# Rescheduling the first pass of a four-layer graph-network kernel, moving the narrow layers' low split part to the vector engine, and folding the ELU offset into a later copy

A Trainium2 kernel in raw Bass, reviewed for correctness before it was run.

## The reference

~~~python
import numpy as np
import jax
import jax.numpy as jnp
def _softmax(x, axis=-1):
    return jax.nn.softmax(x, axis=axis)
def _gelu(x):
    return jax.nn.gelu(x, approximate=True)
def _silu(x):
    return jax.nn.silu(x)
def _sigmoid(x):
    return jax.nn.sigmoid(x)
def _layernorm(x, axis=-1, eps=1e-05):
    m = jnp.mean(x, axis=axis, keepdims=True)
    v = jnp.var(x, axis=axis, keepdims=True)
    return (x - m) / jnp.sqrt(v + eps)
def _scatter_add(tgt, idx, src, axis=0):
    return tgt.at[idx].add(src)
def _segment_sum(src, seg, n):
    return jax.ops.segment_sum(src, seg, n)
kernel_name = 'mk_adj_preln_d4_adj_r2_b9b0d0'
def setup_inputs(seed: int=0):
    np.random.seed(seed)
    _w = jnp.asarray
    def _rec_inputs():
        import jax
        import jax.numpy as jnp
        _gk = jax.random.key(seed)
        x = -0.0005207 + 1.001 * jax.random.normal(jax.random.fold_in(_gk, 1), (8, 1024, 128), jnp.float32)
        _w = (1.0 + jnp.arange(1024, dtype=jnp.float32)) ** (-0.5)
        _w = _w / _w.mean()
        _pij = jnp.clip(0.0078125 * _w[:, None] * _w[None, :], 0.0, 1.0)
        _a = jax.random.uniform(jax.random.fold_in(_gk, 2), (8, 1024, 1024)) < _pij
        adj = _a.astype(jnp.int32)
        return (x, adj)
    x, adj = _rec_inputs()
    def _L0_gnn_setup():
        import jax, jax.numpy as jnp
        import numpy as np
        B, N, DIN, H, D = (16, 512, 128, 4, 32)
        NEG = -9000000000000000.0
        key = jax.random.key(seed)
        k1, k2, k3, k4 = jax.random.split(key, 4)
        x = jax.random.normal(k1, (B, N, DIN), jnp.float32)
        adj = jax.random.randint(k2, (B, N, N), 0, 2, jnp.int32)
        W = jax.random.normal(k3, (DIN, H * D), jnp.float32) * np.float32(1.0 / np.sqrt(DIN))
        b = jnp.zeros((H * D,), jnp.float32)
        a = jax.random.normal(k4, (2 * D, 1), jnp.float32) * np.float32(0.1)
        return {'x': x, 'adj': adj, 'W': W, 'b': b, 'a': a}
    _L0_gnn_all = _L0_gnn_setup()
    _L0_gnn_in = {k: v for k, v in _L0_gnn_all.items() if k in ('W', 'b', 'a')}
    del _L0_gnn_all
    def _L1_gnn_setup():
        import jax, jax.numpy as jnp
        import numpy as np
        BN_EPS = 0.001
        NEG_INF = -1e+30
        def _masked_row_softmax(adjT):
            mask = adjT != 0
            logits = jnp.where(mask, adjT, NEG_INF)
            p = jax.nn.softmax(logits, axis=-1)
            return jnp.where(mask, p, 0.0)
        def _batch_norm(x, gamma, beta):
            mean = jnp.mean(x, axis=(0, 1), keepdims=True)
            var = jnp.var(x, axis=(0, 1), keepdims=True)
            return (x - mean) * jax.lax.rsqrt(var + BN_EPS) * gamma + beta
        key = jax.random.key(seed)
        ks = jax.random.split(key, 4)
        B, N, F = (1, 4096, 128)
        C0, C1 = (128, 128)
        features = jax.random.normal(ks[0], (B, N, F), dtype=jnp.float32)
        adj = jax.random.randint(ks[1], (B, N, N), 0, 2, dtype=jnp.int32)
        kernel_1 = jax.random.normal(ks[2], (F, C0), dtype=jnp.float32) * (1.0 / np.sqrt(F))
        kernel_2 = jax.random.normal(ks[3], (C0, C1), dtype=jnp.float32) * (1.0 / np.sqrt(C0))
        return {'features': features, 'adj': adj, 'kernel_1': kernel_1, 'bias_1': jnp.zeros((C0,), jnp.float32), 'gamma_1': jnp.ones((C0,), jnp.float32), 'beta_1': jnp.zeros((C0,), jnp.float32), 'kernel_2': kernel_2, 'bias_2': jnp.zeros((C1,), jnp.float32), 'gamma_2': jnp.ones((C1,), jnp.float32), 'beta_2': jnp.zeros((C1,), jnp.float32)}
    _L1_gnn_all = _L1_gnn_setup()
    _L1_gnn_in = {k: v for k, v in _L1_gnn_all.items() if k in ('kernel_1', 'bias_1', 'gamma_1', 'beta_1', 'kernel_2', 'bias_2', 'gamma_2', 'beta_2')}
    del _L1_gnn_all
    def _L2_gnn_setup():
        import jax, jax.numpy as jnp
        import numpy as np
        ALPHA = 0.2
        NEG = -9000000000000000.0
        key = jax.random.key(seed)
        ks = jax.random.split(key, 6)
        B, N, F, H, D = (16, 256, 128, 8, 32)
        x = jax.random.normal(ks[0], (B, N, F), dtype=jnp.float32)
        adj = jax.random.randint(ks[1], (B, N, N), 0, 2, dtype=jnp.int32)
        W1 = jax.random.normal(ks[2], (H, F, D), dtype=jnp.float32) * (1.414 * (6.0 / (F + D)) ** 0.5)
        a1 = jax.random.normal(ks[3], (H, 2 * D), dtype=jnp.float32) * 0.2
        W2 = jax.random.normal(ks[4], (H * D, F), dtype=jnp.float32) * (1.414 * (6.0 / (H * D + F)) ** 0.5)
        a2 = jax.random.normal(ks[5], (2 * F,), dtype=jnp.float32) * 0.2
        return {'x': x, 'adj': adj, 'W1': W1, 'a1': a1, 'W2': W2, 'a2': a2}
    _L2_gnn_all = _L2_gnn_setup()
    _L2_gnn_in = {k: v for k, v in _L2_gnn_all.items() if k in ('W1', 'a1', 'W2', 'a2')}
    del _L2_gnn_all
    def _L3_gnn_setup():
        import jax, jax.numpy as jnp
        import numpy as np
        ALPHA = 0.2
        NEG_INF = -1000000000.0
        key = jax.random.key(seed)
        k1, k2, k3, k4 = jax.random.split(key, 4)
        B, N, F_in, F_out = (4, 2048, 128, 128)
        h = jax.random.normal(k1, (B, N, F_in), dtype=jnp.float32)
        adj = jax.random.randint(k2, (B, N, N), 0, 2, dtype=jnp.int32)
        limW = np.sqrt(6.0 / (F_in + F_out))
        W = jax.random.uniform(k3, (F_in, F_out), jnp.float32, -limW, limW)
        lima = np.sqrt(6.0 / (2 * F_out + 1))
        a = jax.random.uniform(k4, (2 * F_out,), jnp.float32, -lima, lima)
        return {'h': h, 'adj': adj, 'W': W, 'a': a}
    _L3_gnn_all = _L3_gnn_setup()
    _L3_gnn_in = {k: v for k, v in _L3_gnn_all.items() if k in ('W', 'a')}
    del _L3_gnn_all
    return {'x': x, 'adj': adj, 'L0_gnn_W': _L0_gnn_in['W'], 'L0_gnn_b': _L0_gnn_in['b'], 'L0_gnn_a': _L0_gnn_in['a'], 'L1_gnn_kernel_1': _L1_gnn_in['kernel_1'], 'L1_gnn_bias_1': _L1_gnn_in['bias_1'], 'L1_gnn_gamma_1': _L1_gnn_in['gamma_1'], 'L1_gnn_beta_1': _L1_gnn_in['beta_1'], 'L1_gnn_kernel_2': _L1_gnn_in['kernel_2'], 'L1_gnn_bias_2': _L1_gnn_in['bias_2'], 'L1_gnn_gamma_2': _L1_gnn_in['gamma_2'], 'L1_gnn_beta_2': _L1_gnn_in['beta_2'], 'L2_gnn_W1': _L2_gnn_in['W1'], 'L2_gnn_a1': _L2_gnn_in['a1'], 'L2_gnn_W2': _L2_gnn_in['W2'], 'L2_gnn_a2': _L2_gnn_in['a2'], 'L3_gnn_W': _L3_gnn_in['W'], 'L3_gnn_a': _L3_gnn_in['a']}
def reference(x, adj, L0_gnn_W, L0_gnn_b, L0_gnn_a, L1_gnn_kernel_1, L1_gnn_bias_1, L1_gnn_gamma_1, L1_gnn_beta_1, L1_gnn_kernel_2, L1_gnn_bias_2, L1_gnn_gamma_2, L1_gnn_beta_2, L2_gnn_W1, L2_gnn_a1, L2_gnn_W2, L2_gnn_a2, L3_gnn_W, L3_gnn_a):
    import jax
    import jax.numpy as jnp
    def _L0_gnn_ref(x, adj, W, b, a):
        import jax, jax.numpy as jnp
        import numpy as np
        B, N, DIN, H, D = (16, 512, 128, 4, 32)
        NEG = -9000000000000000.0
        Bb, Nn, _ = x.shape
        h = (x @ W + b).reshape(Bb, Nn, H, D)
        a_i, a_j = (a[:D, 0], a[D:, 0])
        e_i = jnp.einsum('bnhd,d->bnh', h, a_i)
        e_j = jnp.einsum('bnhd,d->bnh', h, a_j)
        e = e_i[:, :, None, :] + e_j[:, None, :, :]
        e = jnp.where(e > 0, e, 0.2 * e)
        e = jnp.where(adj[..., None] > 0, e, NEG)
        attn = jax.nn.softmax(e, axis=2)
        out = jnp.einsum('bijh,bjhd->bihd', attn, h)
        return out.reshape(Bb, Nn, H * D)
    def _L1_gnn_ref(features, adj, kernel_1, bias_1, gamma_1, beta_1, kernel_2, bias_2, gamma_2, beta_2):
        import jax, jax.numpy as jnp
        import numpy as np
        BN_EPS = 0.001
        NEG_INF = -1e+30
        def _masked_row_softmax(adjT):
            mask = adjT != 0
            logits = jnp.where(mask, adjT, NEG_INF)
            p = jax.nn.softmax(logits, axis=-1)
            return jnp.where(mask, p, 0.0)
        def _batch_norm(x, gamma, beta):
            mean = jnp.mean(x, axis=(0, 1), keepdims=True)
            var = jnp.var(x, axis=(0, 1), keepdims=True)
            return (x - mean) * jax.lax.rsqrt(var + BN_EPS) * gamma + beta
        adjT = jnp.transpose(adj.astype(jnp.float32), (0, 2, 1))
        w = _masked_row_softmax(adjT)
        region = jnp.matmul(w, features)
        region = jnp.matmul(region, kernel_1) + bias_1
        region = _batch_norm(region, gamma_1, beta_1)
        people = jnp.matmul(jnp.transpose(w, (0, 2, 1)), region)
        people = jnp.matmul(people, kernel_2) + bias_2
        people = _batch_norm(people, gamma_2, beta_2)
        return people
    def _L2_gnn_ref(x, adj, W1, a1, W2, a2):
        import jax, jax.numpy as jnp
        import numpy as np
        ALPHA = 0.2
        NEG = -9000000000000000.0
        mask = adj > 0
        h = jnp.einsum('bnf,hfd->bhnd', x, W1)
        D = h.shape[-1]
        f1 = jnp.einsum('bhnd,hd->bhn', h, a1[:, :D])
        f2 = jnp.einsum('bhnd,hd->bhn', h, a1[:, D:])
        e = jax.nn.leaky_relu(f1[..., :, None] + f2[..., None, :], ALPHA)
        e = jnp.where(mask[:, None, :, :], e, NEG)
        att = jax.nn.softmax(e, axis=-1)
        hp = jnp.einsum('bhij,bhjd->bhid', att, h)
        hp = jax.nn.elu(hp)
        B, H, N, Dh = hp.shape
        xc = hp.transpose(0, 2, 1, 3).reshape(B, N, H * Dh)
        h2 = jnp.einsum('bnk,kc->bnc', xc, W2)
        C = h2.shape[-1]
        g1 = jnp.einsum('bnc,c->bn', h2, a2[:C])
        g2 = jnp.einsum('bnc,c->bn', h2, a2[C:])
        e2 = jax.nn.leaky_relu(g1[:, :, None] + g2[:, None, :], ALPHA)
        e2 = jnp.where(mask, e2, NEG)
        att2 = jax.nn.softmax(e2, axis=-1)
        hp2 = jnp.einsum('bij,bjc->bic', att2, h2)
        return jax.nn.elu(hp2) + x
    def _L3_gnn_ref(h, adj, W, a):
        import jax, jax.numpy as jnp
        import numpy as np
        ALPHA = 0.2
        NEG_INF = -1000000000.0
        F_out = W.shape[1]
        Wh = jnp.einsum('bnf,fo->bno', h, W)
        a_i, a_j = (a[:F_out], a[F_out:])
        si = Wh @ a_i
        sj = Wh @ a_j
        e = si[:, :, None] + sj[:, None, :]
        e = jnp.where(e > 0, e, ALPHA * e)
        e = jnp.where(adj > 0, e, NEG_INF)
        attention = jax.nn.softmax(e, axis=-1)
        h_prime = jnp.einsum('bij,bjo->bio', attention, Wh)
        return jax.nn.elu(h_prime)
    h = jnp.maximum(_layernorm(x, axis=-1), 0.0)
    x = x + _L0_gnn_ref(h, adj, L0_gnn_W, L0_gnn_b, L0_gnn_a)
    h = jnp.maximum(_layernorm(x, axis=-1), 0.0)
    x = x + _L1_gnn_ref(h, adj, L1_gnn_kernel_1, L1_gnn_bias_1, L1_gnn_gamma_1, L1_gnn_beta_1, L1_gnn_kernel_2, L1_gnn_bias_2, L1_gnn_gamma_2, L1_gnn_beta_2)
    h = jnp.maximum(_layernorm(x, axis=-1), 0.0)
    x = x + _L2_gnn_ref(h, adj, L2_gnn_W1, L2_gnn_a1, L2_gnn_W2, L2_gnn_a2)
    h = jnp.maximum(_layernorm(x, axis=-1), 0.0)
    x = x + _L3_gnn_ref(h, adj, L3_gnn_W, L3_gnn_a)
    return x
_drawn_inputs = setup_inputs
def setup_inputs(seed=0):
    import zlib
    import numpy as np
    out = dict(_drawn_inputs(seed))
    spreads = {'L0_gnn_b': (0.0, 0.1),
     'L1_gnn_bias_1': (0.0, 0.8),
     'L1_gnn_gamma_1': (1.0, 0.2),
     'L1_gnn_beta_1': (0.0, 0.1),
     'L1_gnn_bias_2': (0.0, 0.8),
     'L1_gnn_gamma_2': (1.0, 0.2),
     'L1_gnn_beta_2': (0.0, 0.1)}
    factors = {'L3_gnn_a': 3.032}
    for name, (base, spread) in spreads.items():
        noise = np.random.default_rng([zlib.crc32(name.encode()), seed]).standard_normal(out[name].shape)
        drawn = base * np.exp(spread * noise) if base else spread * noise
        out[name] = jnp.asarray(drawn.astype(out[name].dtype))
    for name, factor in factors.items():
        out[name] = (out[name] * factor).astype(out[name].dtype)
    return out
~~~

## The kernel before

This version passed the check below.

Parts that the change does not touch are left out, as marked.

~~~python
from contextlib import ExitStack
import concourse.bass as bass
from concourse import mybir
ALU = mybir.AluOpType
ACT = mybir.ActivationFunctionType
AX = mybir.AxisListType
F32 = mybir.dt.float32
BF16 = mybir.dt.bfloat16
I32 = mybir.dt.int32
U8 = mybir.dt.uint8
P = 128
BANK = 512
LN_EPS = 1e-5
BN_EPS = 1e-3
SLOPE = 0.2
LIFT = 60.0
BIG = float(2 ** 60)
NT = 8
NG = 4
def gnn_stack(nc, x, adj, L0_W, L0_b, L0_a, k1, bias1, gamma1, beta1, k2, bias2, gamma2, beta2,
              W1, a1, W2, a2, L3_W, L3_a, out):
    B, N, F = x.shape
    NTL = N // P
    HALVES = N // BANK
    EDGES = [0, 3, 6, 8]
    assert F == P and NTL == 8 and HALVES == 2
    HB = B // 2
# ... lines 28 to 38 left out
    TA = (0, 1, 3, 4, 6, 7)
    LA = Layer("l0", 4, L0_W.shape[1] // 4, 1, TA)
    LB = Layer("l2a", W1.shape[0], W1.shape[2], 1, TA)
    LC = Layer("l2b", 1, W2.shape[1], W2.shape[0] // P, ())
    LD = Layer("l3", 1, L3_W.shape[1], 1, ())
    LAYERS = [LA, LB, LC, LD]
    HM, HWM = LB.H, LB.H * LB.W
    GC = 3 * P
    NGR = len(EDGES) - 1
    U0 = 3 * NGR * NTL
    SUMS = {"M0": range(0, 4), "M1": range(4, NTL)}
    NS = 3
    ORDER_A = (("T0", 0), ("PC", -1), ("M1", 0), ("S1", 0), ("K0", 0), ("T1", 0), ("X0", 1), ("S2", 0), ("K1", 0),
               ("T2", 0), ("X1", 1), ("S3", 0), ("K2", 0), ("T3", 0),
               ("nA", 1), ("K3", 0), ("nF", 0), ("PA", 0), ("Pz", -1), ("XT", 1), ("nB", 1), ("PB", 0), ("nC", 1),
               ("Xz", 1), ("PG", 0), ("nD", 1), ("nE", 1), ("S0", 1), ("M0", 1))
    ORDER_B = (("Bl", 1), ("Ba", 1), ("Bg", 0))
    ORDER_C = (("T0", 0), ("CA", -1), ("CB", -1), ("M1", 0), ("S1", 0), ("K0", 0), ("T1", 0), ("CC", -1), ("S2", 0),
               ("K1", 0), ("T2", 0), ("CD", -1), ("S3", 0), ("K2", 0), ("T3", 0), ("CE", -1), ("S4", 0), ("K3", 0),
               ("T4", 0), ("C0", -1), ("S5", 0), ("K4", 0), ("T5", 0), ("C1", -1), ("S6", 0), ("K5", 0), ("T6", 0),
               ("C2", -1), ("S7", 0), ("T7", 0), ("CF", -1), ("nX", 0), ("nL", 1), ("DA", -1), ("K6", 0), ("DB", -1),
               ("K7", 0), ("nA", 1), ("DC", -1), ("DD", -1), ("nN", 1), ("nF", 0), ("DE", -1), ("D0", -1), ("nB", 1),
               ("D1", -1), ("nC", 1), ("D2", -1), ("nD", 1), ("nE", 1), ("ML", 1), ("DF", -1), ("S0", 1), ("M0", 1))
    def walk(eng, order, piece):
        def iteration(b):
# ... lines 64 to 77 left out
    x1_dram = nc.dram_tensor("x1_scratch", (B, P, NTL, F), F32, kind="Internal").ap()
    y1_dram = nc.dram_tensor("y1_scratch", (B, P, N), F32, kind="Internal").ap()
    y2_dram = nc.dram_tensor("y2_scratch", (B, P, N), F32, kind="Internal").ap()
    mask_dram = nc.dram_tensor("mask_scratch", (B, P, NTL, N), BF16, kind="Internal").ap()
    f1_dram = {L: nc.dram_tensor(f"f1_{L.name}", (B, L.H, N), F32, kind="Internal").ap() for L in LAYERS}
    with ExitStack() as ctx:
        def sb(name, shape, dt=F32):
            return ctx.enter_context(nc.sbuf_tensor(name, shape, dt))
        def sem(name):
            return ctx.enter_context(nc.semaphore(name))
        maskbuf = sb("maskbuf", [P, 2, NTL, N], BF16)
        tu = sb("tu", [P, NTL, N], BF16)
        TG = sb("TG", [P, NT + NG, N], BF16)
        T, G = TG[:, 0:NT], TG[:, NT:NT + NG]
# ... lines 92 to 104 left out
        TW = twf[:, 0:NTL * GC].rearrange("p (s n) -> p s n", n=GC)
        UW = twf[:, NTL * GC:2 * NTL * GC].rearrange("p (s n) -> p s n", n=GC)
# ... lines 107 to 127 left out
        ps = ctx.enter_context(nc.psum_tensor("ps", [P, 8, BANK], F32))
# ... lines 129 to 145 left out
        SN = Stream("N", 0, LB.H, hf=hfN, o=oN, u=uN, Xp=XpN, xr=xrN, xn=xnN)
        SW = Stream("W", 4, 1, hf=hfW, o=oW, u=uW, Xp=XpW, xr=xrW, xn=xnW)
        for L in LAYERS:
            L.S = SW if L.wide else SN
        atmp = uW[:, 0:512]
        abc = {LA: scratch[:, 1024:1088], LB: scratch[:, 0:512], LC: scratch[:, 512:768], LD: scratch[:, 768:1024]}
        q = {n: sem(n) for n in (
            "w_in", "sp_waits", "cst", "wprod", "wred", "adj_in0", "adj_in1", "adj_in2", "adj_cvt", "mT_ps", "mT",
            "mask_out", "mask_in", "deg0", "deg", "x_in", "x1", "x1_out",
            "hi", "r1", "mid", "lo", "reg_ps", "reg",
            "regT_ps", "regT", "y1_ps", "y1", "y1s", "y1_out", "bag0", "bpow0", "bs0", "bt0", "bag1", "bpow1", "bs1",
            "bt1", "y1_in", "z", "G_ps", "Gf", "y2_ps", "y2", "y2s", "y2_out",
            "y2_in", "x1_in", "yn", "ynT_ps", "x2", "emp", "empW", "l2a", "xsum", "x3", "out_x", "out")}
        block = ctx.enter_context(nc.Block())
        def hinT_of(L):
            if L.wide:
                return XpW[:, 0:2 * L.K * N].bitcast(F32)
            return scratch[:, L.H * L.W * NTL:][:, 0:N] if L is LA else scratch[:, 0:N]
        def frow_of(L):
            return uW[:, 0:N] if L.wide else hfN[:, L.H * L.W * NTL:][:, 0:N] if L is LA else scratch[:, N:2 * N]
        def ms_view(L):
            return scratch[:, 0:NTL * L.H * L.W].rearrange("p (t h w) -> p t h w", h=L.H, w=L.W)
        def hf_view(L):
            return L.S.t["hf"][:, 0:NTL * L.H * L.W].rearrange("p (t h w) -> p t h w", h=L.H, w=L.W)
        def o_view(L):
            return L.S.t["o"][:, 0:NTL * L.HD].rearrange("p (t h d) -> p t h d", h=L.H, d=L.D)
        def xp_view(L):
            return L.S.t["Xp"][:, 0:NTL * 6 * L.H * L.W].rearrange("p (t k h c w) -> p t k h c w", k=3, h=L.H, c=2,
                                                                 w=L.W)
        def xt_view(L, t):
            n = 2 * L.H * L.W
            return L.S.t["xr"][:, t * n:(t + 1) * n].rearrange("p (h c w) -> p h c w", c=2, w=L.W)
# ... lines 178 to 188 left out
        def _(sp):
# ... lines 190 to 253 left out
            def piece_c(name, b, par):
                if name == "nL":
                    wait(q["xsum"], b + 1)
                    sp.dma_start(xnN[:, :, :].rearrange("p t f -> p (t f)"), y2_dram[b]).then_inc(q["y2_in"], 16)
                    sp.dma_start(xcN[:, :, :], x1_dram[b]).then_inc(q["x1_in"], 16)
                elif name == "nC":
                    store_f_rows(LB, b)
# ... lines 261 to 269 left out
                elif name == "DF":
                    wait(q["x3"], b + 3)
                    sp.dma_start(out_t[b], xcW[:, :, :]).then_inc(q["out"], 16)
            walk(sp, ORDER_A, piece_a)
# ... lines 274 to 280 left out
        def pool_rstd(pool, S, turn):
            s, t = S.s, S.t
            pool.wait_ge(s["moments"], turn * NTL + NTL)
            nc.gpsimd.tensor_tensor(t["vpe"][:, :], t["mv"][:, :, 1], lneps[:, :], ALU.add).then_inc(s["nmr1"], 1)
            nc.gpsimd.tensor_scalar(t["nm"][:, :], t["mv"][:, :, 0], -1.0, None, ALU.mult).then_inc(s["nmr1"], 1)
            pool.wait_ge(s["nmr1"], turn * 2 + 2)
            nc.gpsimd.tensor_tensor(t["rstd"][:, :], t["vpe"][:, :], mhalf[:, :], ALU.pow).then_inc(s["pow"], 1)
            pool.wait_ge(s["pow"], turn + 1)
            nc.gpsimd.tensor_tensor(t["nmr"][:, :], t["nm"][:, :], t["rstd"][:, :], ALU.mult).then_inc(s["rstd"], 1)
        def pool_parts(pool, b, L):
            s = L.S.s
            for t in range(NTL):
                pool.wait_ge(s["xhi"], L.turn(b) * NTL + (t + 1))
                nc.gpsimd.tensor_tensor(xt_view(L, t), xt_view(L, t), xp_view(L)[:, t, 0], ALU.subtract)\
                    .then_inc(s["xr"], 1)
            for t in range(NTL):
                pool.wait_ge(s["xmid"], L.turn(b) * NTL + (t + 1))
                nc.gpsimd.tensor_tensor(xp_view(L)[:, t, 2], xt_view(L, t), xp_view(L)[:, t, 1],
                                        ALU.subtract).then_inc(s["xlo"], 1)
        def pool_complement(pool, b, par, L, g):
            s = L.S.s
            n = (EDGES[g + 1] - EDGES[g]) * P
            for jt in range(NTL):
                at = L.turn(b) * (NGR * NTL) + (g * NTL + jt + 1)
                pool.wait_ge(s["t"], at + NGR * NTL)
                pool.wait_ge(s["t_used"], at)
                nc.gpsimd.tensor_tensor(UW[:, jt, 0:n], mask_of(L, par)[:, jt, EDGES[g] * P:EDGES[g + 1] * P],
                                        TW[:, jt, 0:n], ALU.subtract).then_inc(s["u"], 1)
        @block.gpsimd
        def _(pool):
            pool.memset(identF[:, :], 0.0).then_inc(q["cst"], 1)
            pool.memset(ones[:, :], 1.0).then_inc(q["cst"], 1)
            pool.memset(cmean[:, :], 1.0 / N).then_inc(q["cst"], 1)
            pool.memset(mhalf[:, :], -0.5).then_inc(q["cst"], 1)
            pool.memset(lneps[:, :], LN_EPS).then_inc(q["cst"], 1)
            pool.memset(cols[:, 6:7], LIFT).then_inc(q["cst"], 1)
            pool.wait_ge(q["cst"], 6)
            pool.affine_select(out=identF[:, :], in_=identF[:, :], compare_op=ALU.not_equal, fill=1.0, base=0,
                               pattern=[[-1, P]], channel_multiplier=1).then_inc(q["cst"], 1)
            pool.wait_ge(q["cst"], 7)
            pool.tensor_copy(identB[:, :], identF[:, :]).then_inc(q["cst"], 1)
            def piece_a(name, b, par):
                if name == "nA":
                    pool_rstd(pool, SN, norm_turn(LA, b))
                elif name == "nD":
                    pool_parts(pool, b, LA)
                elif name == "PA":
                    pool_rstd(pool, SW, norm_turn(None, b))
            def piece_c(name, b, par):
# ... lines 330 to 342 left out
                pool.tensor_tensor(bsc[:, n, 1:2], bsc[:, n, 0:1], mhalf[:, 0:1], ALU.pow)\
                    .then_inc(q[f"bpow{n}"], 1)
            walk(pool, ORDER_C, piece_c)
        def act_b(act, b, L):
            s, bank = L.S.s, L.S.bank
            for k in range(L.K):
                for h in range(HALVES):
                    n = k * HALVES + h
                    act.wait_ge(s["hT_ps"], hT_before(L, b) + (n + 1))
                    nc.scalar.activation(hinT_of(L)[:, n * BANK:(n + 1) * BANK], ps[:, hT_bank(L, n), :],
                                         ACT.Copy if L is LC else ACT.Relu).then_inc(s["hinT"], 1)
        def hT_before(L, b):
            return HALVES * L.turn(b) if not L.wide else b * (HALVES * (LC.K + LD.K)) + (HALVES * LC.K if L is LD else 0)
        def hT_bank(L, n):
            return 4 + n if L.wide else 2 + n
        def act_c(act, b, L):
            s, t, H2 = L.S.s, L.S.t, 2 * L.H
            fb = 4 if L.wide else 2
            act.wait_ge(s["frow_ps"], HALVES * L.turn(b) + HALVES)
            nc.scalar.activation(frow_of(L)[0:H2, :].rearrange("p (a n) -> p a n", a=2), ps[0:H2, fb:fb + 2, :],
                                 ACT.Copy).then_inc(s["frow"], 1)
            act.wait_ge(s["mean_ps"], L.turn(b) + 1)
            nc.scalar.activation(t["meanb"][:, 0:L.H * L.W], ps[:, L.S.bank + (2 if L.wide else 0), 0:L.H * L.W],
                                 ACT.Copy).then_inc(s["mean"], 1)
            act.wait_ge(s["g2"], L.turn(b) + 1)
            nc.scalar.activation(t["bb"][:, 0, 0:L.H, :], t["g2"][:, 0:L.H, :], ACT.Exp, bias=cols[:, 6:7])\
# ... lines 369 to 372 left out
            nc.scalar.activation(t["crow"][:, 0:L.H, :], t["cpos"][:, 0:L.H, :], ACT.Exp, scale=SLOPE - 1.0,
                                 bias=cols[:, 6:7]).then_inc(s["expo"], 1)
        def act_d(act, b, L):
            s = L.S.s
            for t in range(NTL):
                act.wait_ge(s["xf"], L.turn(b) * NTL + (t + 1))
                nc.scalar.activation(xp_view(L)[:, t, 0], xt_view(L, t), ACT.Copy).then_inc(s["xhi"], 1)
        def act_e(act, b, L):
            s = L.S.s
            for t in range(NTL):
                act.wait_ge(s["xr"], L.turn(b) * NTL + (t + 1))
                nc.scalar.activation(xp_view(L)[:, t, 1], xt_view(L, t), ACT.Copy).then_inc(s["xmid"], 1)
        def act_sums(act, b, L, tiles):
            s = L.S.s
            act.wait_ge(s["frow_out"], L.turn(b) * 16 + 16)
            for it in tiles:
                act.wait_ge(s["ms_ps"], L.turn(b) * NTL + (it + 1))
                nc.scalar.activation(ms_view(L)[:, it], ps[:, it % 2, 0:L.H * L.W].rearrange(
                    "p (h w) -> p h w", h=L.H), ACT.Copy).then_inc(s["ms"], 1)
        def act_signs(act, b, L, h):
            s, na = L.S.s, len(L.act_tiles)
            act.wait_ge(s[f"f1_{h % 2}"], f1_count(L, b, h))
            if h == 0:
                act.wait_ge(s["xlo"], L.turn(b) * NTL + NTL)
            for n, jt in enumerate(L.act_tiles):
                c = (h % 2) * na + n
# ... lines 399 to 401 left out
                nc.scalar.activation(G[:, c % NG, :], F1N[:, h % 2, :], ACT.Relu, scale=-BIG,
                                     bias=L.S.t["nbf2"][:, h, jt:jt + 1]).then_inc(s["g"], 1)
        def f1_count(L, b, h):
            return (b * (L.H // 2) + (h // 2 + 1 + (B * LA.H // 2 if L is LB else 0))) * 16
        def elu_turn(L, b):
            return b + 0 if L is LB else L.turn(b)
        def act_elu(act, b, L):
            act.wait_ge(L.S.s["emin"], elu_turn(L, b) + 1)
            hf = L.S.t["hf"]
            nc.scalar.activation(hf[:, 0:NTL * L.HD], hf[:, 0:NTL * L.HD], ACT.Exp).then_inc(L.S.s["eexp"], 1)
        @block.scalar
        def _(act):
            act.wait_ge(q["cst"], 8)
            act.sem_inc(q["adj_cvt"], NS)
            act.sem_inc(q["z"], 1)
            def n_piece(name, b, par, L):
                if name == "nB":
                    act_b(act, b, L)
                elif name == "nC":
                    act_c(act, b, L)
                elif name == "nD":
                    act_d(act, b, L)
# ... lines 424 to 429 left out
            def piece_a(name, b, par):
# ... lines 431 to 444 left out
                elif name == "PB":
                    act.wait_ge(SW.s["xn"], norm_turn(None, b) * NTL + NTL)
                    nc.scalar.activation(parts[1][:, :, 0, :], xnW[:, :, :], ACT.Relu).then_inc(q["hi"], 1)
                    act.wait_ge(q["r1"], b + 1)
                    nc.scalar.activation(parts[1][:, :, 1, :], oW[:, :].rearrange("p (t f) -> p t f", f=F), ACT.Copy)\
# ... lines 450 to 455 left out
                elif name == "PC":
# ... lines 457 to 460 left out
                    for h in range(HALVES):
# ... lines 462 to 464 left out
                        nc.scalar.activation(hfW[:, h * BANK:(h + 1) * BANK], ps[:, 6 + h, :], ACT.Identity,
                                             bias=cols[:, 0:1]).then_inc(q["y1"], 1)
            def piece_b(name, b, par):
                if name == "Ba":
                    act.wait_ge(q["y1_in"], b * 16 + 16)
                    nc.scalar.activation(scratch[:, 0:N], hfN[:, 0:N], ACT.Identity, scale=bsc[:, 0, 2:3],
                                         bias=bsc[:, 0, 3:4]).then_inc(q["z"], 1)
                    for t in range(NTL):
                        if t % 4 == 0:
# ... lines 474 to 476 left out
                    act.wait_ge(q["Gf"], b * NTL + NTL)
                    nc.scalar.activation(parts[par][:, :, 0, :], xnN[:, :, :], ACT.Copy).then_inc(q["hi"], 1)
                    act.wait_ge(q["r1"], b + (B + 1))
                    nc.scalar.activation(parts[par][:, :, 1, :], oN[:, 0:N].rearrange("p (t f) -> p t f", f=F),
                                         ACT.Copy).then_inc(q["mid"], 1)
                elif name == "Bg":
                    act.wait_ge(q["y2_out"], b * 16 + 16)
                    act.wait_ge(q["y2s"], 2 * b + 4)
                    for h in range(HALVES):
                        act.wait_ge(q["y2_ps"], 2 * b + (h + 1))
                        nc.scalar.activation(hfW[:, h * BANK:(h + 1) * BANK], ps[:, 2 * par + h, :], ACT.Identity,
                                             bias=cols[:, 3:4]).then_inc(q["y2"], 1)
            def piece_c(name, b, par):
                if name == "nA":
# ... lines 491 to 523 left out
        def dve_normalise(dve, S, turn, xc):
            s, xn, rstd, nmr = S.s, *(S.t[n] for n in ("xn", "rstd", "nmr"))
            dve.wait_ge(s["rstd"], turn + 1)
            for t in range(NTL):
                nc.vector.tensor_scalar(xn[:, t, :], xc[:, t, :], rstd[:, t:t + 1], nmr[:, t:t + 1],
                                        ALU.mult, ALU.add).then_inc(s["xn"], 1)
        def dve_b(dve, b, L):
            s, H, H2, bank, ff = L.S.s, L.H, 2 * L.H, L.S.bank, L.S.t["ff"]
# ... lines 532 to 548 left out
        def dve_c(dve, b, L):
# ... lines 550 to 557 left out
            dve.wait_ge(s["m2_ps"], L.turn(b) + 1)
            nc.vector.tensor_copy(m2[:, 0:H], ps[:, 7 if L.wide else 1, H:H2]).then_inc(s["m2"], 1)
            dve.wait_ge(s["m2"], L.turn(b) + 1)
            m2v = m2[:, 0:H].unsqueeze(2).to_broadcast((P, H, NTL))
            nc.vector.tensor_tensor(g2[:, 0:H, :], ff[:, H:H2, :], m2v, ALU.subtract).then_inc(s["g2"], 1)
            nc.vector.tensor_tensor(cpos[:, 0:H, :], ff[:, 0:H, :], m2v, ALU.add).then_inc(s["c0"], 1)
            nc.vector.tensor_scalar(nf2[:, 0:H, :], ff[:, H:H2, :], -1.0, None, ALU.mult).then_inc(s["c0"], 1)
            nc.vector.tensor_scalar(nbf2[:, 0:H, :], ff[:, H:H2, :], -BIG, None, ALU.mult).then_inc(s["c0"], 1)
            dve.wait_ge(s["c0"], 3 * L.turn(b) + 3)
            nc.vector.tensor_scalar(cpos[:, 0:H, :], cpos[:, 0:H, :], 0.0, None, ALU.max).then_inc(s["c1"], 1)
        def dve_d(dve, b, L):
            s, H, bb, hv = L.S.s, L.H, L.S.t["bb"], hf_view(L)
            dve.wait_ge(s["expo"], 3 * L.turn(b) + 3)
            dve.wait_ge(s["hf"], L.turn(b) * (NTL + 1) + (NTL + 1))
            for t in range(NTL):
                nc.vector.tensor_tensor(
                    xt_view(L, t), hv[:, t].unsqueeze(2).to_broadcast((P, H, 2, L.W)),
                    bb[:, :, 0:H, t].rearrange("p c h -> p h c").unsqueeze(3).to_broadcast((P, H, 2, L.W)),
                    ALU.mult).then_inc(s["xf"], 1)
        def dve_divide(dve, L, h, src, step):
            s, den, empty = L.S.s, L.S.t["den"], L.S.t["empty"]
            nc.vector.tensor_tensor(den[:, 0, :], src[:, :, L.D], empty[:, :], ALU.add).then_inc(s["cmb"], 1)
            dve.wait_ge(s["cmb"], step + 1)
            nc.vector.reciprocal(den[:, 1, :], den[:, 0, :]).then_inc(s["cmb"], 1)
            dve.wait_ge(s["cmb"], step + 2)
            nc.vector.tensor_tensor(o_view(L)[:, :, h, :], src[:, :, 0:L.D],
                                    den[:, 1, :].unsqueeze(2).to_broadcast((P, NTL, L.D)), ALU.mult)\
                .then_inc(s["cmb"], 1)
        def dve_combine(dve, b, L, h):
# ... lines 587 to 595 left out
            for a in range(2):
                nc.vector.tensor_tensor(uv[:, a], ms_view(L)[:, 4 * a:4 * a + 4, h, :], acc[:, a, :, 1, :],
                                        ALU.subtract).then_inc(s["cmb"], 1)
            dve.wait_ge(s["cmb"], step + 2)
            nc.vector.tensor_tensor(ut, ut, L.S.t["crow"][:, h, :].unsqueeze(2).to_broadcast((P, NTL, L.W)), ALU.mult)\
                .then_inc(s["cmb"], 1)
            dve.wait_ge(s["cmb"], step + 3)
            nc.vector.tensor_tensor(uv, uv, acc[:, :, :, 0, :], ALU.add).then_inc(s["free"], 1)
            dve.wait_ge(s["free"], head + 3)
            dve_divide(dve, L, h, ut, step + 3)
        def dve_thresholds(dve, b, par, L, h):
# ... lines 607 to 609 left out
            if h == 0:
                dve.wait_ge(s["xlo"], L.turn(b) * NTL + NTL)
            for jt in range(NTL):
                dve.wait_ge(s["t_used"], head * NTL + (jt + 1))
# ... lines 614 to 622 left out
        def dve_group(dve, b, par, L, g):
# ... lines 624 to 627 left out
            if g == 0:
                dve.wait_ge(s["f1_0"], L.turn(b) * 16 + 16)
                dve.wait_ge(s["c0"], 3 * L.turn(b) + 3)
                dve.wait_ge(s["xlo"], L.turn(b) * NTL + NTL)
            for jt in range(NTL):
                dve.wait_ge(s["t_used"], L.turn(b) * (NGR * NTL) + (g * NTL + jt + 1))
# ... lines 634 to 636 left out
        def dve_combine_group(dve, b, L, g):
# ... lines 638 to 645 left out
            dve.wait_ge(s["cmb"], L.turn(b) * 6 + (g + 1))
            nc.vector.tensor_tensor(ut, ut, tv, ALU.add).then_inc(s["free"], 1)
        def dve_mean(dve, b, L):
            s, empty = L.S.s, L.S.t["empty"]
            dve.wait_ge(s["cmb"], L.turn(b) * 6 + 6 if L.wide else L.head(b, 0) * 6 + (6 * L.H + 1))
            dve.wait_ge(s["mean"], L.turn(b) + 1)
            mvw = L.S.t["meanb"][:, 0:L.H * L.W].rearrange("p (h w) -> p h w", w=L.W)[:, :, 0:L.D]
            for t in range(NTL):
                nc.vector.scalar_tensor_tensor(out=o_view(L)[:, t], in0=mvw, scalar=empty[:, t:t + 1],
                                               in1=o_view(L)[:, t], op0=ALU.mult, op1=ALU.add).then_inc(s["fin"], 1)
            dve.wait_ge(s["fin"], L.turn(b) * NTL + NTL)
        def dve_elu(dve, b, L):
            s, n, o, hf = L.S.s, NTL * L.HD, L.S.t["o"], L.S.t["hf"]
            nc.vector.tensor_scalar(hf[:, 0:n], o[:, 0:n], 0.0, None, ALU.min).then_inc(s["emin"], 1)
            dve.wait_ge(s["eexp"], elu_turn(L, b) + 1)
            nc.vector.scalar_tensor_tensor(out=o[:, 0:n], in0=o[:, 0:n], scalar=0.0, in1=hf[:, 0:n],
                                           op0=ALU.max, op1=ALU.add).then_inc(s["elu"], 1)
            dve.wait_ge(s["elu"], elu_turn(L, b) + 1)
        @block.vector
        def _(dve):
# ... lines 666 to 672 left out
            def fold(dst, w, vec, H, D):
# ... lines 674 to 676 left out
                dve.wait_ge(q["wprod"], wr[0])
                nc.vector.tensor_reduce(dst, av, axis=AX.X, op=ALU.add).then_inc(q["wred"], 1)
                wr[1] += 1
                dve.wait_ge(q["wred"], wr[1])
# ... lines 681 to 685 left out
                    av = abc[L].rearrange("p (a c d) -> p a c d", a=1, c=2)
                    vec = [av[:, :, c, :].to_broadcast((P, L.H, L.D)) for c in range(2)]
                for c in range(2):
                    at = slice(L.HD + c * L.H, L.HD + (c + 1) * L.H)
                    for kk in range(L.K):
                        fold(wcat[L][:, kk, at], wcat[L][:, kk, 0:L.HD].rearrange("p (h d) -> p h d", h=L.H),
                             vec[c], L.H, L.D)
                    if L is LA:
                        fold(bcat[:, at], bcat[:, 0:L.HD].rearrange("p (h d) -> p h d", h=L.H), vec[c], L.H, L.D)
            dve.wait_ge(q["cst"], 8)
            def batchnorm(n):
                dve.wait_ge(q[f"y{n + 1}s"], B * HALVES + (2, 4)[n])
                nc.vector.bn_aggr(bmv[:, n, :], bst[n][:, :, :].rearrange("p a s -> p (a s)")).then_inc(q[f"bag{n}"], 1)
                dve.wait_ge(q[f"bag{n}"], 1)
                nc.vector.tensor_scalar(bsc[:, n, 0:1], bmv[:, n, 1:2], BN_EPS, None, ALU.add).then_inc(q[f"bag{n}"], 1)
                dve.wait_ge(q[f"bpow{n}"], 1)
                nc.vector.tensor_tensor(bsc[:, n, 2:3], bsc[:, n, 1:2], cols[:, 3 * n + 1:3 * n + 2], ALU.mult)\
                    .then_inc(q[f"bs{n}"], 1)
                dve.wait_ge(q[f"bs{n}"], 1)
# ... lines 705 to 707 left out
                nc.vector.tensor_tensor(bsc[:, n, 3:4], cols[:, 3 * n + 2:3 * n + 3], bsc[:, n, 1:2], ALU.subtract)\
                    .then_inc(q[f"bt{n}"], 1)
            def n_piece(name, b, par, L):
                if name == "nB":
                    dve_b(dve, b, L)
                elif name == "nC":
                    dve_c(dve, b, L)
                elif name == "nD":
                    dve_d(dve, b, L)
                elif name[0] == "S":
                    dve_thresholds(dve, b, par, L, int(name[1]))
                elif name[0] == "K":
                    dve_combine(dve, b, L, int(name[1]))
            flat = "p (t f) -> p t f"
            def piece_a(name, b, par):
                n_piece(name, b, par, LA)
                if name == "nA":
                    dve.wait_ge(q["x_in"], b * 16 + 16)
                    dve_norm(dve, SN, norm_turn(LA, b), x_of(par))
                elif name == "nC":
                    dve.wait_ge(q["mT"], b * NTL + NTL)
                    nc.vector.tensor_scalar(SN.t["empty"][:, :], outdeg[:, :], 0.0, None, ALU.is_equal)\
                        .then_inc(q["deg0"], 1)
                    nc.vector.tensor_scalar(rin[:, :], indeg[:, :], 1.0, None, ALU.max).then_inc(q["deg0"], 1)
                    dve.wait_ge(q["deg0"], 2 * b + 2)
                    nc.vector.tensor_copy(empty_all[:, b, :], SN.t["empty"][:, :]).then_inc(q["deg"], 1)
                    nc.vector.reciprocal(rin_all[:, b, :], rin[:, :]).then_inc(q["deg"], 1)
                elif name == "nF":
# ... lines 736 to 742 left out
                elif name == "PB":
                    r1 = oW[:, :].rearrange(flat, f=F)
                    dve.wait_ge(q["hi"], b + 1)
                    nc.vector.scalar_tensor_tensor(out=r1, in0=xnW[:, :, :], scalar=0.0, in1=parts[1][:, :, 0, :],
                                                   op0=ALU.max, op1=ALU.subtract).then_inc(q["r1"], 1)
                    dve.wait_ge(q["mid"], b + 1)
                    nc.vector.tensor_tensor(parts[1][:, :, 2, :], r1, parts[1][:, :, 1, :], ALU.subtract)\
# ... lines 750 to 770 left out
            def piece_c(name, b, par):
                if name == "nA":
                    dve.wait_ge(q["x1_in"], b * 16 + 16)
                    dve.wait_ge(q["ynT_ps"], 2 * b + 2)
                    for h in range(HALVES):
                        xv = xcN[:, 4 * h:4 * h + 4, :]
                        nc.vector.tensor_tensor(xv, xv, ps[:, 2 + h, :].rearrange(flat, f=F), ALU.add)\
                            .then_inc(q["x2"], 1)
                    dve.wait_ge(q["x2"], 2 * b + 2)
                    dve_stats(dve, SN, norm_turn(LB, b), xcN)
                elif name == "nN":
                    dve_normalise(dve, SN, norm_turn(LB, b), xcN)
                if name == "K0":
                    dve.wait_ge(q["emp"], b + 1)
                elif name == "S0":
                    dve.wait_ge(q["mask_in"], b * 16 + (16 * B + 16))
                n_piece(name, b, par, LB)
                if name == "nC":
                    nc.vector.tensor_copy(SN.t["empty"][:, :], empty_all[:, b, :]).then_inc(q["emp"], 1)
                elif name == "nF":
                    dve_mean(dve, b, LB)
                    dve_elu(dve, b, LB)
                    nc.vector.tensor_scalar(oN[:, :], oN[:, :], -1.0, None, ALU.add).then_inc(q["l2a"], 1)
                elif name == "nX":
                    nc.vector.scalar_tensor_tensor(out=xsN[:, :, :], in0=xnN[:, :, :], scalar=0.0, in1=xcN[:, :, :],
                                                   op0=ALU.max, op1=ALU.add).then_inc(q["xsum"], 1)
                elif name in ("CB", "DB"):
                    dve_b(dve, b, wide_of(name))
                elif name in ("CC", "DC"):
                    dve_c(dve, b, wide_of(name))
                elif name in ("CD", "DD"):
                    dve_d(dve, b, wide_of(name))
                elif name == "CA":
                    nc.vector.tensor_copy(SW.t["empty"][:, :], empty_all[:, b, :]).then_inc(q["empW"], 1)
                elif name == "DA":
                    dve_norm(dve, SW, norm_turn(LD, b), xcW)
# ... lines 807 to 811 left out
                if name in ("CF", "DF"):
                    L = wide_of(name)
                    dve.wait_ge(q["empW"], b + 1)
                    dve_combine_group(dve, b, L, NGR - 1)
                    dve.wait_ge(SW.s["free"], L.turn(b) * NGR + (NGR + 2))
# ... lines 817 to 820 left out
                    if L is LC:
                        dve.wait_ge(q["out"], b * 16 + 16)
                        nc.vector.scalar_tensor_tensor(out=xcW[:, :, :], in0=ov, scalar=-1.0, in1=xsN[:, :, :],
                                                       op0=ALU.add, op1=ALU.add).then_inc(q["out_x"], 1)
                        dve.wait_ge(q["out_x"], b + 1)
                    else:
                        nc.vector.scalar_tensor_tensor(out=xcW[:, :, :], in0=ov, scalar=-1.0, in1=xcW[:, :, :],
                                                       op0=ALU.add, op1=ALU.add).then_inc(q["x3"], 1)
            walk(dve, ORDER_A, piece_a)
            batchnorm(0)
# ... lines 831 to 833 left out
        def free_banks(pe, b, L):
            pe.wait_ge(L.S.s["free"], (L.turn(b) * NGR if L.wide else L.head(b, 0)) + 2)
        def pe_b(pe, b, L):
            s, ff, xn = L.S.s, L.S.t["ff"], L.S.t["xn"]
            free_banks(pe, b, L)
            for k in range(L.K):
                for t in range(NTL):
                    if L is LC:
                        if k == 0 and t == 0:
                            pe.wait_ge(q["l2a"], b + 1)
                        src = oN[:, :].rearrange("p (t k f) -> p t k f", k=L.K, f=P)[:, t, k, :]
                    else:
                        pe.wait_ge(s["xn"], norm_turn(L, b) * NTL + (t + 1))
                        src = xn[:, t, :]
                    tr = nc.tensor.transpose(ps[:, hT_bank(L, k * HALVES + t // 4), (t % 4) * P:(t % 4 + 1) * P], src,
                                             identF[:, :])
                    if t % 4 == 3:
                        tr.then_inc(s["hT_ps"], 1)
            for t in range(NTL):
                pe.wait_ge(s["hinT"], hT_before(L, b) + (L.K * HALVES if L.K > 1 else t // 4 + 1))
                if t >= 2:
                    pe.wait_ge(s["hf"], L.turn(b) * (NTL + 1) + t)
# ... lines 856 to 878 left out
        def pe_sums(pe, b, par, L, tiles):
# ... lines 880 to 882 left out
            for it in tiles:
                if it >= 2:
                    pe.wait_ge(s["ms"], L.turn(b) * NTL + (it - 1))
                for jt in range(NTL):
                    if it == 0:
                        pe.wait_ge(s["xlo"], L.turn(b) * NTL + (jt + 1))
                    for part in range(3):
                        mm = nc.tensor.matmul(ps[:, it % 2, 0:L.H * L.W], mask[:, jt, it * P:(it + 1) * P],
# ... lines 891 to 909 left out
        def pe_group(pe, b, L, g):
            s, xv, bank = L.S.s, xp_view(L), 4 + 2 * (g % 2)
            pe.wait_ge(s["free"], L.turn(b) * NGR + (g + 1))
            if g == 0:
                pe.wait_ge(s["xlo"], L.turn(b) * NTL + NTL)
            if g == 1:
                pe.wait_ge(s["mean"], L.turn(b) + 1)
# ... lines 917 to 922 left out
                        for part in range(3):
                            mm = nc.tensor.matmul(
                                ps[:, bank + c, n * L.W:(n + 1) * L.W], tile[:, jt, n * P:(n + 1) * P],
                                xv[:, jt, part, 0, c, :], start=(jt == 0 and n == 0 and part == 0),
                                stop=(jt == NTL - 1 and n == EDGES[g + 1] - EDGES[g] - 1 and part == 2),
                                skip_group_check=True)
                mm.then_inc(s["t_used"], 1)
        @block.tensor
        def _(pe):
            pe.wait_ge(q["cst"], 8)
            pe.wait_ge(q["wred"], 12)
            def n_piece(name, b, par, L):
                if name == "nB":
                    pe_b(pe, b, L)
                elif name == "nC":
                    pe_c(pe, b, L)
                elif name in ("M0", "M1"):
                    pe_sums(pe, b, par, L, SUMS[name])
                elif name[0] == "T":
# ... lines 942 to 997 left out
            def piece_c(name, b, par):
                if name == "nA":
                    pe.wait_ge(q["yn"], b + 1)
                    pe.wait_ge(SN.s["free"], LB.head(b, 0) + 1)
                    for t in range(NTL):
                        tr = nc.tensor.transpose(ps[:, 2 + t // 4, (t % 4) * P:(t % 4 + 1) * P],
                                                 xnN[:, t, :], identF[:, :])
                        if t % 4 == 3:
                            tr.then_inc(q["ynT_ps"], 1)
                if name == "M0":
                    pe.wait_ge(q["mask_in"], b * 16 + (16 * B + 16))
# ... lines 1009 to 1018 left out
_INS = ['x', 'adj', 'L0_gnn_W', 'L0_gnn_b', 'L0_gnn_a', 'L1_gnn_kernel_1', 'L1_gnn_bias_1', 'L1_gnn_gamma_1',
        'L1_gnn_beta_1', 'L1_gnn_kernel_2', 'L1_gnn_bias_2', 'L1_gnn_gamma_2', 'L1_gnn_beta_2', 'L2_gnn_W1',
        'L2_gnn_a1', 'L2_gnn_W2', 'L2_gnn_a2', 'L3_gnn_W', 'L3_gnn_a']
def kernel(**inputs):
# ... lines 1023 to 1028 left out
    for name in _INS:
        a = _np.ascontiguousarray(inputs[name])
        arrays[f"in_{name}"] = a
        args.append(nc.dram_tensor(f"in_{name}", a.shape, _mybir.dt.from_np(a.dtype), kind="ExternalInput").ap())
    x = inputs["x"]
    o = nc.dram_tensor("out", tuple(x.shape), _mybir.dt.float32, kind="ExternalOutput").ap()
# ... lines 1035 to 1038 left out
~~~

## The change

The change spreads the first pass's region-branch work (`PA`, `PB`, `PG`, `PC`) over the next graph's attention heads, so that it fills gaps instead of lengthening the turn between graphs. The next graph's projection `nB` now starts before the current graph's finish `nF`. The narrow layers' third bf16 part moves from the Pool engine to the vector engine as `dve_e`. ELU's trailing minus one becomes a bias on the copy that evacuates the transposed input, which removes a full-width vector operation and the semaphore `l2a`.

~~~diff
--- before.py
+++ after.py
@@ -47,12 +47,12 @@
     NGR = len(EDGES) - 1
     U0 = 3 * NGR * NTL
     SUMS = {"M0": range(0, 4), "M1": range(4, NTL)}
     NS = 3
-    ORDER_A = (("T0", 0), ("PC", -1), ("M1", 0), ("S1", 0), ("K0", 0), ("T1", 0), ("X0", 1), ("S2", 0), ("K1", 0),
-               ("T2", 0), ("X1", 1), ("S3", 0), ("K2", 0), ("T3", 0),
-               ("nA", 1), ("K3", 0), ("nF", 0), ("PA", 0), ("Pz", -1), ("XT", 1), ("nB", 1), ("PB", 0), ("nC", 1),
-               ("Xz", 1), ("PG", 0), ("nD", 1), ("nE", 1), ("S0", 1), ("M0", 1))
+    ORDER_A = (("T0", 0), ("PA", -1), ("M1", 0), ("S1", 0), ("K0", 0), ("PB", -1), ("T1", 0), ("S2", 0), ("K1", 0),
+               ("Xz", 0), ("PG", -1), ("T2", 0), ("X0", 1), ("S3", 0), ("K2", 0), ("PC", -1), ("T3", 0), ("X1", 1),
+               ("nA", 1), ("Pz", -1), ("XT", 1), ("K3", 0), ("nB", 1), ("nF", 0), ("nC", 1),
+               ("nD", 1), ("nE", 1), ("S0", 1), ("M0", 1))
     ORDER_B = (("Bl", 1), ("Ba", 1), ("Bg", 0))
     ORDER_C = (("T0", 0), ("CA", -1), ("CB", -1), ("M1", 0), ("S1", 0), ("K0", 0), ("T1", 0), ("CC", -1), ("S2", 0),
                ("K1", 0), ("T2", 0), ("CD", -1), ("S3", 0), ("K2", 0), ("T3", 0), ("CE", -1), ("S4", 0), ("K3", 0),
                ("T4", 0), ("C0", -1), ("S5", 0), ("K4", 0), ("T5", 0), ("C1", -1), ("S6", 0), ("K5", 0), ("T6", 0),
@@ -154,9 +154,9 @@
             "mask_out", "mask_in", "deg0", "deg", "x_in", "x1", "x1_out",
             "hi", "r1", "mid", "lo", "reg_ps", "reg",
             "regT_ps", "regT", "y1_ps", "y1", "y1s", "y1_out", "bag0", "bpow0", "bs0", "bt0", "bag1", "bpow1", "bs1",
             "bt1", "y1_in", "z", "G_ps", "Gf", "y2_ps", "y2", "y2s", "y2_out",
-            "y2_in", "x1_in", "yn", "ynT_ps", "x2", "emp", "empW", "l2a", "xsum", "x3", "out_x", "out")}
+            "y2_in", "x1_in", "yn", "ynT_ps", "x2", "emp", "empW", "xsum", "x3", "out_x", "out")}
         block = ctx.enter_context(nc.Block())
         def hinT_of(L):
             if L.wide:
                 return XpW[:, 0:2 * L.K * N].bitcast(F32)
@@ -292,12 +292,13 @@
             for t in range(NTL):
                 pool.wait_ge(s["xhi"], L.turn(b) * NTL + (t + 1))
                 nc.gpsimd.tensor_tensor(xt_view(L, t), xt_view(L, t), xp_view(L)[:, t, 0], ALU.subtract)\
                     .then_inc(s["xr"], 1)
-            for t in range(NTL):
-                pool.wait_ge(s["xmid"], L.turn(b) * NTL + (t + 1))
-                nc.gpsimd.tensor_tensor(xp_view(L)[:, t, 2], xt_view(L, t), xp_view(L)[:, t, 1],
-                                        ALU.subtract).then_inc(s["xlo"], 1)
+            if L.wide:
+                for t in range(NTL):
+                    pool.wait_ge(s["xmid"], L.turn(b) * NTL + (t + 1))
+                    nc.gpsimd.tensor_tensor(xp_view(L)[:, t, 2], xt_view(L, t), xp_view(L)[:, t, 1],
+                                            ALU.subtract).then_inc(s["xlo"], 1)
         def pool_complement(pool, b, par, L, g):
             s = L.S.s
             n = (EDGES[g + 1] - EDGES[g]) * P
             for jt in range(NTL):
@@ -313,12 +314,13 @@
             pool.memset(cmean[:, :], 1.0 / N).then_inc(q["cst"], 1)
             pool.memset(mhalf[:, :], -0.5).then_inc(q["cst"], 1)
             pool.memset(lneps[:, :], LN_EPS).then_inc(q["cst"], 1)
             pool.memset(cols[:, 6:7], LIFT).then_inc(q["cst"], 1)
-            pool.wait_ge(q["cst"], 6)
+            pool.memset(cols[:, 7:8], -1.0).then_inc(q["cst"], 1)
+            pool.wait_ge(q["cst"], 7)
             pool.affine_select(out=identF[:, :], in_=identF[:, :], compare_op=ALU.not_equal, fill=1.0, base=0,
                                pattern=[[-1, P]], channel_multiplier=1).then_inc(q["cst"], 1)
-            pool.wait_ge(q["cst"], 7)
+            pool.wait_ge(q["cst"], 8)
             pool.tensor_copy(identB[:, :], identF[:, :]).then_inc(q["cst"], 1)
             def piece_a(name, b, par):
                 if name == "nA":
                     pool_rstd(pool, SN, norm_turn(LA, b))
@@ -348,10 +350,14 @@
             for k in range(L.K):
                 for h in range(HALVES):
                     n = k * HALVES + h
                     act.wait_ge(s["hT_ps"], hT_before(L, b) + (n + 1))
-                    nc.scalar.activation(hinT_of(L)[:, n * BANK:(n + 1) * BANK], ps[:, hT_bank(L, n), :],
-                                         ACT.Copy if L is LC else ACT.Relu).then_inc(s["hinT"], 1)
+                    if L is LC:
+                        nc.scalar.activation(hinT_of(L)[:, n * BANK:(n + 1) * BANK], ps[:, hT_bank(L, n), :],
+                                             ACT.Identity, bias=cols[:, 7:8]).then_inc(s["hinT"], 1)
+                    else:
+                        nc.scalar.activation(hinT_of(L)[:, n * BANK:(n + 1) * BANK], ps[:, hT_bank(L, n), :],
+                                             ACT.Relu).then_inc(s["hinT"], 1)
         def hT_before(L, b):
             return HALVES * L.turn(b) if not L.wide else b * (HALVES * (LC.K + LD.K)) + (HALVES * LC.K if L is LD else 0)
         def hT_bank(L, n):
             return 4 + n if L.wide else 2 + n
@@ -410,9 +416,9 @@
             hf = L.S.t["hf"]
             nc.scalar.activation(hf[:, 0:NTL * L.HD], hf[:, 0:NTL * L.HD], ACT.Exp).then_inc(L.S.s["eexp"], 1)
         @block.scalar
         def _(act):
-            act.wait_ge(q["cst"], 8)
+            act.wait_ge(q["cst"], 9)
             act.sem_inc(q["adj_cvt"], NS)
             act.sem_inc(q["z"], 1)
             def n_piece(name, b, par, L):
                 if name == "nB":
@@ -573,8 +579,14 @@
                 nc.vector.tensor_tensor(
                     xt_view(L, t), hv[:, t].unsqueeze(2).to_broadcast((P, H, 2, L.W)),
                     bb[:, :, 0:H, t].rearrange("p c h -> p h c").unsqueeze(3).to_broadcast((P, H, 2, L.W)),
                     ALU.mult).then_inc(s["xf"], 1)
+        def dve_e(dve, b, L):
+            s = L.S.s
+            for t in range(NTL):
+                dve.wait_ge(s["xmid"], L.turn(b) * NTL + (t + 1))
+                nc.vector.tensor_tensor(xp_view(L)[:, t, 2], xt_view(L, t), xp_view(L)[:, t, 1], ALU.subtract)\
+                    .then_inc(s["xlo"], 1)
         def dve_divide(dve, L, h, src, step):
             s, den, empty = L.S.s, L.S.t["den"], L.S.t["empty"]
             nc.vector.tensor_tensor(den[:, 0, :], src[:, :, L.D], empty[:, :], ALU.add).then_inc(s["cmb"], 1)
             dve.wait_ge(s["cmb"], step + 1)
@@ -691,9 +703,9 @@
                         fold(wcat[L][:, kk, at], wcat[L][:, kk, 0:L.HD].rearrange("p (h d) -> p h d", h=L.H),
                              vec[c], L.H, L.D)
                     if L is LA:
                         fold(bcat[:, at], bcat[:, 0:L.HD].rearrange("p (h d) -> p h d", h=L.H), vec[c], L.H, L.D)
-            dve.wait_ge(q["cst"], 8)
+            dve.wait_ge(q["cst"], 9)
             def batchnorm(n):
                 dve.wait_ge(q[f"y{n + 1}s"], B * HALVES + (2, 4)[n])
                 nc.vector.bn_aggr(bmv[:, n, :], bst[n][:, :, :].rearrange("p a s -> p (a s)")).then_inc(q[f"bag{n}"], 1)
                 dve.wait_ge(q[f"bag{n}"], 1)
@@ -713,8 +725,10 @@
                 elif name == "nC":
                     dve_c(dve, b, L)
                 elif name == "nD":
                     dve_d(dve, b, L)
+                elif name == "nE":
+                    dve_e(dve, b, L)
                 elif name[0] == "S":
                     dve_thresholds(dve, b, par, L, int(name[1]))
                 elif name[0] == "K":
                     dve_combine(dve, b, L, int(name[1]))
@@ -789,9 +803,8 @@
                     nc.vector.tensor_copy(SN.t["empty"][:, :], empty_all[:, b, :]).then_inc(q["emp"], 1)
                 elif name == "nF":
                     dve_mean(dve, b, LB)
                     dve_elu(dve, b, LB)
-                    nc.vector.tensor_scalar(oN[:, :], oN[:, :], -1.0, None, ALU.add).then_inc(q["l2a"], 1)
                 elif name == "nX":
                     nc.vector.scalar_tensor_tensor(out=xsN[:, :, :], in0=xnN[:, :, :], scalar=0.0, in1=xcN[:, :, :],
                                                    op0=ALU.max, op1=ALU.add).then_inc(q["xsum"], 1)
                 elif name in ("CB", "DB"):
@@ -839,9 +852,9 @@
             for k in range(L.K):
                 for t in range(NTL):
                     if L is LC:
                         if k == 0 and t == 0:
-                            pe.wait_ge(q["l2a"], b + 1)
+                            pe.wait_ge(SN.s["elu"], b + 1)
                         src = oN[:, :].rearrange("p (t k f) -> p t k f", k=L.K, f=P)[:, t, k, :]
                     else:
                         pe.wait_ge(s["xn"], norm_turn(L, b) * NTL + (t + 1))
                         src = xn[:, t, :]
@@ -928,9 +941,9 @@
                                 skip_group_check=True)
                 mm.then_inc(s["t_used"], 1)
         @block.tensor
         def _(pe):
-            pe.wait_ge(q["cst"], 8)
+            pe.wait_ge(q["cst"], 9)
             pe.wait_ge(q["wred"], 12)
             def n_piece(name, b, par, L):
                 if name == "nB":
                     pe_b(pe, b, L)
~~~

## The check

The check is the build for the chip, then a run in the instruction-level simulator with its race detector on. The run must end, and the outputs must be finite and agree with the reference within bounds. The ways it can end:

A. it passes
B. a data race: two accesses to the same memory (SBUF, PSUM or DRAM) that nothing orders, a PSUM bank conflict among them
C. a semaphore race: a wait that different increments can meet, or an increment or clear that is not ordered with a wait and can change what the wait sees
D. deadlock or hang: instructions wait on each other for ever, whether the build finds the cycle, the simulator stops, or the run times out
E. NaN or inf turns up in an output or on the way
F. wrong values: finite, but they differ from the reference by more than the check allows
G. a read of memory that was never written or still holds another tile's data, or an access out of bounds
H. the build refuses the kernel: no space, an operand or instruction that the hardware rules do not allow, or a check of the builder such as low-precision accumulation
I. the chip stops the program with an error

## The review, before the run

**Constants.** Pool now issues seven memsets, waits for 7, runs `affine_select` (8), waits for 8, then copies (9). The visible ACT, DVE and PE waits are all 9. `cols[:, 7:8]` needs an eighth column; the allocation is not shown and the diff does not alter it. This is a small risk.

**ELU fold.** `SN.s["elu"]` is incremented only for LB, once per graph, because `elu_turn` is `b` there. `pe.wait_ge(SN.s["elu"], b + 1)` therefore covers the final write of `oN`. Transposing elu+1 and then applying Identity with bias -1 gives the same value. No other visible code reads `oN` expecting the subtraction. Safe.

**`dve_e`.** On SN, every `xlo` increment now comes from DVE, eight per turn for both LA and LB. On SW it stays with Pool. The chain is `xf` (DVE), `xhi` (ACT), `xr` (Pool), `xmid` (ACT), `xlo` (DVE), and each stage sits at `nD` or `nE` in order. There is no cycle.

**Deadlock.** Every engine walks the same order, and each visible wait looks back in it: `PA`→`PB`→`PG`→`PC`→`Pz`, `X0`/`X1`→`XT`, `K3`→`nB`. Shift -1 already existed in this pass, so the drain iteration exists.

**PSUM banks 4–7.** PE's sequence before was PC(b-1), XT(b+1), PG(b), PC(b). It is now PG(b-1), PC(b-1), XT(b+1), PG(b), which is the same cyclic sequence. Existing bank guards keep their meaning.

**Buffers held longer.** PG(b-1) now runs one iteration later, just before X0(b+1) refills an adjacency buffer of the same parity. This holds if ACT's PG piece waits for `reg_ps`, which is likely but hidden. `rin_all` and `empty_all` are indexed by graph and are safe.

**`nF` after `nB`: least trusted.** `nF(b)` runs `dve_mean`, where DVE reads `meanb` as `mvw` in eight `scalar_tensor_tensor` instructions. `meanb` is one buffer per stream with no parity. In `nC(b+1)`, ACT overwrites it with `nc.scalar.activation(t["meanb"][:, 0:L.H * L.W], ...)`. The waits before that write in `act_c` are `frow_ps` and `mean_ps`, both from PE. Nothing there waits for `fin`.

The old order protected this indirectly. DVE did `nF(b)`, then `nB(b+1)`, whose `hf` increments release PE's mean matmul, which releases ACT. The pass-C order still has `nF` before `nB`.

The new order on DVE is `K3(b)`, `nB(b+1)`, `nF(b)`, `nC(b+1)`. The last `hf` increment now fires before `dve_mean(b)` starts. PE can transpose `ff`, form mean(b+1) from `hf`, and let ACT write `meanb` while DVE still reads mean(b).

Placing `nF` before `nC` in the list orders only DVE against itself. The Trainium skill's big-picture architecture page says each engine has its own instruction stream and synchronises with the others only through semaphores.

With real numbers, at b=0 the read needs `mean` ≥ 1, long satisfied. The overwrite needs `mean_ps` ≥ 2, and through PE the SN `hf` count should reach 18. All 18 increments precede `nF(0)` on DVE.

The one rescue would be a hidden `pe_c` that issues the mean matmul after a wait on a DVE `nC` result, such as the input to `m2_ps`. ACT consumes frow, then mean, then the `g2` exponentials, which suggests PE issues the mean first. A happens-before detector reports this pair whatever the timing.

Chances: A 27%, B 58%, C 2%, D 3%, E 1%, F 3%, G 2%, H 4%, I 0%.
Forecast: B

## The result

The version failed with a data race.

~~~text
RaceCondition: Single-core race (core 0)
WRITE(meanbN) without proper synchronization with prior op READ(meanbN) which is DVE instruction #204, but this WRITE is only synchronized with DVE instructions through #196.
Prior Instruction I-6136 : DVE TensorScalarPtr out=[dt.float32@oN_set+896:[[2048, 128], [1, 128]]] in=[dt.float32@meanbN_set:[[264, 128], [33, 4], [1, 32]], dt.float32@emptyN_set+7:[[8, 128], [1, 1]], dt.float32@oN_set+896:[[2048, 128], [1, 128]]] op0=AluOpType.mult reverse0=False op1=AluOpType.add reverse1=False apply_transpose=False is_tensor_scalar_addr=False is_scalar_tensor_tensor=True is_tensor_tensor_scan=False negate_second_output=False  update:S[fin_N]++1
Current Instruction I-3056 : ACT Activation wait:S[mean_ps_N]>=2 out=[dt.float32@meanbN_set:[[264, 128], [1, 132]]] in=[dt.float32@ps_set:[[4096, 128], [1, 132]], 0, 1, 0] func=ActivationFunctionType.Copy  update:S[mean_N]++1
~~~

## The repair

A later version passed the same check. Against the failing version:

~~~diff
--- before.py
+++ after.py
@@ -44,19 +44,19 @@
     LAYERS = [LA, LB, LC, LD]
     HM, HWM = LB.H, LB.H * LB.W
     GC = 3 * P
     NGR = len(EDGES) - 1
     U0 = 3 * NGR * NTL
     SUMS = {"M0": range(0, 4), "M1": range(4, NTL)}
     NS = 3
     ORDER_A = (("T0", 0), ("PA", -1), ("M1", 0), ("S1", 0), ("K0", 0), ("PB", -1), ("T1", 0), ("S2", 0), ("K1", 0),
                ("Xz", 0), ("PG", -1), ("T2", 0), ("X0", 1), ("S3", 0), ("K2", 0), ("PC", -1), ("T3", 0), ("X1", 1),
-               ("nA", 1), ("Pz", -1), ("XT", 1), ("K3", 0), ("nB", 1), ("nF", 0), ("nC", 1),
+               ("nA", 1), ("Pz", -1), ("XT", 1), ("K3", 0), ("nF", 0), ("nB", 1), ("nC", 1),
                ("nD", 1), ("nE", 1), ("S0", 1), ("M0", 1))
     ORDER_B = (("Bl", 1), ("Ba", 1), ("Bg", 0))
     ORDER_C = (("T0", 0), ("CA", -1), ("CB", -1), ("M1", 0), ("S1", 0), ("K0", 0), ("T1", 0), ("CC", -1), ("S2", 0),
                ("K1", 0), ("T2", 0), ("CD", -1), ("S3", 0), ("K2", 0), ("T3", 0), ("CE", -1), ("S4", 0), ("K3", 0),
                ("T4", 0), ("C0", -1), ("S5", 0), ("K4", 0), ("T5", 0), ("C1", -1), ("S6", 0), ("K5", 0), ("T6", 0),
                ("C2", -1), ("S7", 0), ("T7", 0), ("CF", -1), ("nX", 0), ("nL", 1), ("DA", -1), ("K6", 0), ("DB", -1),
                ("K7", 0), ("nA", 1), ("DC", -1), ("DD", -1), ("nN", 1), ("nF", 0), ("DE", -1), ("D0", -1), ("nB", 1),
                ("D1", -1), ("nC", 1), ("D2", -1), ("nD", 1), ("nE", 1), ("ML", 1), ("DF", -1), ("S0", 1), ("M0", 1))
     def walk(eng, order, piece):
~~~

## Why

The fault is one pair of neighbours in `ORDER_A`: `("nB", 1), ("nF", 0), ("nC", 1)`. The next graph's projection now runs before the current graph's finish.

The shared buffer is `t["meanb"]`. The stream has one of it, with no parity. `dve_mean` reads it as `mvw` in eight `scalar_tensor_tensor` instructions, and ACT rewrites it in `act_c`.

The message identifies both sides.

- **The read.** It takes its scalar from `emptyN_set+7` and works on `oN_set+896`. Since 896 is 7 × 128, it is the eighth instruction of the loop, t = 7. Its input pattern of 4 heads, stride 33 and width 32 fits layer `l0`, whose 4 × 33 = 132 elements the write covers.
- **The write.** It waits for `S[mean_ps_N]>=2`. In `act_c` that wait is `L.turn(b) + 1`, so the write belongs to turn 1, the stream's second.

The order of events is as follows.

1. DVE finishes `K3` for the first graph and runs `nB` for the second, which signals the projected rows.
2. PE forms the second graph's mean from those rows and raises `mean_ps` to 2.
3. ACT, in `nC`, has waited only on `frow_ps` and `mean_ps`, both signalled by PE. It overwrites `meanb`.
4. DVE, on its own stream, may still be in the first graph's `nF`, reading `meanb`.

Listing `nF` before `nC` orders DVE against itself. It does not hold ACT, because nothing in the shown part of `act_c` waits for `fin`.

The numbers agree. The write is ordered after DVE #196 and the offending read is #204. The loop has eight reads with no wait between them, so with consecutive numbering they are #197 to #204. The ordering then stops just before the first of them. What #196 is cannot be read from the lines shown. It fits an instruction of the second graph's `nB`.

The repair changes one line of the list, to `("K3", 0), ("nF", 0), ("nB", 1), ("nC", 1)`. DVE now runs `dve_mean` before the next `nB`. `dve_mean` ends with `dve.wait_ge(s["fin"], L.turn(b) * NTL + NTL)`, so all eight reads have completed before DVE can signal any row of the next projection. PE's mean, and so ACT's write, depends on those rows. This is real ordering, the same as before the change, and does not merely silence the check.

Nothing else differs between the failing and the passing version. So `dve_e`, the ELU offset moved to `bias=cols[:, 7:8]`, the `cst` counts of 9, the removal of `l2a`, and the new places of `PA`, `PB`, `Xz`, `PG`, `PC`, `X0` and `X1` were not enough by themselves to cause the failure.

An alternative would keep the early `nB` and have ACT wait on `fin` for the previous turn before writing `meanb` (not run). Whether that alone would pass is open. The run stopped at the first race, and other buffers of the stream might also be reused too early under that order. The mean matmul with its waits, and the instructions that raise `hf`, are among the lines left out, so the middle of the chain is inferred from the message.

## On a chip

It can do harm on a chip: the Trainium skill's big-picture architecture page says that the engines run their own streams in parallel and that unsynchronised access to the same memory is a real hazard. If ACT's write lands during the reads, some tiles get the next graph's mean, and by the code this changes, in this layer's output, only rows whose `empty` flag is set, because the mean is multiplied by that flag; later layers mix rows. Whether ACT actually arrives that early was not measured.

## The review in hindsight

The review was right, and named the buffer, both engines and the trip. The deciding step was to ask what `act_c` waits for before it writes `meanb`: "The waits before that write in `act_c` are `frow_ps` and `mean_ps`, both from PE. Nothing there waits for `fin`." It then compared the DVE order before and after the change and found that the old protection was indirect, running through the `hf` signals of `nB`.

It also rejected the tempting reassurance that `nF` still stands before `nC`, with "orders only DVE against itself". Its prediction of `mean_ps` ≥ 2 for the overwrite is the wait the tool printed.

One thing it left unsaid is why the old order was complete. `dve_mean` ends by waiting for all eight `fin` increments, so DVE signalled the next projection only after the reads had finished. That does not weaken the forecast. The remaining doubt, the hidden `pe_c`, was stated and could not be closed from the lines shown.

## What to carry to other kernels

When pieces of a schedule are swapped, list every single-copy buffer that the moved piece reads. For each, find what held the next writer back before, including protection that ran through a chain of other engines' signals. A piece list that all engines walk orders each engine only against itself, so a reader listed before another engine's writer still needs a semaphore path from the end of the read to the write. Reordering can cut such a path without touching any wait.
